# A change to a kernel

A Trainium2 kernel in raw Bass. Each change is traced through the code before it is run; then its result is given, and at the end why.

## The inputs

From the reference program:

~~~python
kernel_name = 'mk_adaln_d1_jaxref_r8_e23f24'
_drawn_inputs = setup_inputs
def setup_inputs(seed: int=0):
    np.random.seed(seed)
    _w = jnp.asarray
    def _L0_attn_setup():
        import jax, jax.numpy as jnp
        import numpy as np
        HIDDEN = 128
        B, S = (8, 256)
        key = jax.random.key(seed)
        k_in, k_w, k_b = jax.random.split(key, 3)
        inputs = jax.random.normal(k_in, (B, S, HIDDEN), dtype=jnp.float32)
        Wq = jax.random.normal(k_w, (HIDDEN, HIDDEN), dtype=jnp.float32) / np.sqrt(HIDDEN)
        bq = jax.random.normal(k_b, (HIDDEN,), dtype=jnp.float32) * 0.01
        return {'inputs': inputs, 'Wq': Wq, 'bq': bq}
    _L0_attn_in = _L0_attn_setup()
    def _L0_ffn_setup():
        import jax, jax.numpy as jnp
        import numpy as np
        B, S, H, FFN, E = (2, 256, 128, 512, 8)
        key = jax.random.key(seed)
        k0, k1, k2, k3 = jax.random.split(key, 4)
        return {'hidden_states': jax.random.normal(k0, (B, S, H), dtype=jnp.float32), 'Wr': jax.random.normal(k1, (H, E), dtype=jnp.float32) * 0.02, 'br': jnp.zeros((E,), dtype=jnp.float32), 'W1': jax.random.normal(k2, (E, H, FFN), dtype=jnp.float32) * 0.02, 'W2': jax.random.normal(k3, (E, FFN, H), dtype=jnp.float32) * 0.02}
    _L0_ffn_in = _L0_ffn_setup()
    _L0_c = _w((lambda *s: np.random.randn(*s).astype(np.float32) * 0.05)(16, 128))
    _L0_wmod = _w((lambda *s: np.random.randn(*s).astype(np.float32) * 0.05)(128, 6 * 128) * 128 ** (-0.5))
    _d = {'L0_attn_inputs': _L0_attn_in['inputs'], 'L0_attn_Wq': _L0_attn_in['Wq'], 'L0_attn_bq': _L0_attn_in['bq'], 'L0_ffn_Wr': _L0_ffn_in['Wr'], 'L0_ffn_br': _L0_ffn_in['br'], 'L0_ffn_W1': _L0_ffn_in['W1'], 'L0_ffn_W2': _L0_ffn_in['W2'], 'L0_c': _L0_c, 'L0_wmod': _L0_wmod}
    _x0 = _d['L0_attn_inputs']
    _d['L0_attn_inputs'] = jax.random.normal(jax.random.fold_in(jax.random.key(seed), 1), (16, 512, 128), dtype=_x0.dtype)
    del _x0
    return _d
def setup_inputs(seed=0):
    import zlib
    import numpy as np
    out = dict(_drawn_inputs(seed))
    spreads = {'L0_ffn_br': (0.0, 0.8)}
    factors = {'L0_attn_bq': 8.0, 'L0_ffn_Wr': 8.0, 'L0_ffn_W1': 7.475, 'L0_ffn_W2': 7.415}
    for name, (base, spread) in spreads.items():
        noise = np.random.default_rng([zlib.crc32(name.encode()), seed]).standard_normal(out[name].shape)
        drawn = base * np.exp(spread * noise) if base else spread * noise
        out[name] = jnp.asarray(drawn.astype(out[name].dtype))
    for name, factor in factors.items():
        out[name] = (out[name] * factor).astype(out[name].dtype)
    return out
~~~

## The kernel

This version passes the check below. Parts that the changes do not touch are left out, as marked.

~~~python
from collections import namedtuple
from contextlib import ExitStack
import concourse.bass as bass
from concourse import mybir
P = 128
F32 = mybir.dt.float32
F32R = mybir.dt.float32r
BF16 = mybir.dt.bfloat16
I32 = mybir.dt.int32
ALU = mybir.AluOpType
ACT = mybir.ActivationFunctionType
AX_X = mybir.AxisListType.X
EPS = 1e-5
PAYLOADS = 5
X_TILES = 6
Batch = namedtuple("Batch", "n p h q r x xr")
def batch_at(n):
    return Batch(n, n % 2, n // 2, n % PAYLOADS, n // PAYLOADS, n % X_TILES, n // X_TILES)
def adaln_block(nc, x_in, Wq, bq, Wr, br, W1, W2, c_in, wmod, out):
    B, S, H = x_in.shape
    E, _, F = W1.shape
    J = S // P
    KF = F // P
    N = B * S
    ROOT = float(H) ** -0.25
    ROW = 3 * H + 4
    ROW_X1, ROW_GATE, ROW_ID, ROW_PROB = H, 2 * H, 3 * H, 3 * H + 1
    TOK = 2 * P
    REGION = N + TOK
    FULL, HALVES = N // TOK, E - 1
    TILES = FULL + HALVES
    RING = 6
    EARLY = 2 * RING
    EARLY_AFTER = B - 6
    assert (EARLY_AFTER * S - E * (TOK - 1) + TOK - 1) // TOK >= EARLY
    REST = FULL - EARLY
    SEGS = 3 * E
    NO_TAIL = (N - E * (TOK - 1) + TOK - 1) // TOK
    assert EARLY + E <= NO_TAIL <= FULL
    assert H == P and J == 4 and F == 512
    rows_dram = nc.dram_tensor("sorted_rows", [E * REGION + TOK, ROW], F32).ap()
    gates_dram = nc.dram_tensor("stored_gates", [B, 2 * H], F32).ap()
    x_view = x_in.rearrange("b (p j) h -> b p (j h)", j=J)
    out_rows = out.rearrange("b s h -> (b s) h")
    with ExitStack() as ctx:
        def sb(name, shape, dt=F32):
            return ctx.enter_context(nc.sbuf_tensor(name, shape, dt))
        def sem(name):
            return ctx.enter_context(nc.semaphore(name))
        scores = [ctx.enter_context(nc.psum_tensor(f"scores{n}", [P, 512], F32)) for n in range(2)]
        flipped = [ctx.enter_context(nc.psum_tensor(f"flipped{n}", [P, 512], F32)) for n in range(2)]
        mixed = [ctx.enter_context(nc.psum_tensor(f"mixed{n}", [P, 512], F32)) for n in range(2)]
        side = [ctx.enter_context(nc.psum_tensor(f"side{n}", [P, 512], F32)) for n in range(2)]
        ident = sb("ident", [P, P])
        upper = sb("upper", [P, P], BF16)
        ones = sb("ones", [P, P], BF16)
        neg_half = sb("neg_half", [P, J])
        region_i = sb("region_i", [P, E + 1], I32)
        region = sb("region", [P, E + 1])
        order_i = sb("order_i", [P, E], I32)
        order = sb("order", [P, E])
        token_id = sb("token_id", [P, B * J], I32)
        tile_i = sb("tile_i", [1, TILES], I32)
        tile_no = sb("tile_no", [1, TILES])
        pad_rows = sb("pad_rows", [P, ROW])
        wq_sb = sb("wq_sb", [P, H])
        bq_sb = sb("bq_sb", [P, 1])
        bq_root = sb("bq_root", [P, 1])
        wr_sb = sb("wr_sb", [P, E])
        br_sb = sb("br_sb", [P, E])
        w1_parts = sb("w1_parts", [P, E, 2, F], F32R)
        up_slot = sb("up_slot", [P, 2, 2, F], F32R)
        down_slot = sb("down_slot", [P, 3, KF, H])
        w2_sb = sb("w2_sb", [P, E * F])
        cond = sb("cond", [B, H])
        cond_e = sb("cond_e", [B, H])
        cond_d = sb("cond_d", [B, H])
        cond_s = sb("cond_s", [B, H])
# ... lines 79 to 113 left out
        h2_t = sb("h2_t", [P, J * P])
        payload = sb("payload", [P, PAYLOADS, J, ROW])
        logit = sb("logit", [P, J * E])
# ... lines 117 to 223 left out
        attn_done = sem("attn_done")
        den_ready = sem("den_ready")
        x1_ready = sem("x1_ready")
        ln2_stats = sem("ln2_stats")
        ln2_moments = sem("ln2_moments")
        var2_ready = sem("var2_ready")
        rstd2_ready = sem("rstd2_ready")
        xn2_ready = sem("xn2_ready")
        xn2_flipped = sem("xn2_flipped")
        h2t_ready = sem("h2t_ready")
        logits_ready = sem("logits_ready")
        logit_ready = sem("logit_ready")
        logit_e_ready = sem("logit_e_ready")
        route_link = sem("route_link")
        probability_ready = sem("probability_ready")
        mask_ready = sem("mask_ready")
        places_ready = sem("places_ready")
        place_link = sem("place_link")
        slots_ready = sem("slots_ready")
        seen_ready = sem("seen_ready")
        ids_ready = sem("ids_ready")
        h2_flipped = sem("h2_flipped")
        h2_ready = sem("h2_ready")
        scattered = [sem(f"scattered{n}") for n in range(PAYLOADS)]
        counts_ready = sem("counts_ready")
        early_counted = sem("early_counted")
        early_link = sem("early_link")
        early_ready = sem("early_ready")
        plan_link = sem("plan_link")
        plan_ready = sem("plan_ready")
        half_plan_ready = sem("half_plan_ready")
# ... lines 255 to 265 left out
        gated_ready = sem("gated_ready")
# ... lines 267 to 269 left out
        def wait(eng, s, value):
            if value > 0:
                eng.wait_ge(s, value)
        def real(b):
            return 0 <= b.n < B
        def attention_slots(slot):
            for k in range(-2, B):
                slot(k)
        def ffn_slots(slot, first):
            for k in range(first, TILES + 1):
                slot(k)
        def real_tile(t):
            return 0 <= t < TILES
        HALF_TILES = range(TILES - 2 * HALVES + 1, TILES, 2)
        def parts(t):
            return 1 if t in HALF_TILES else 2
        def halves_till(t):
            return sum(n < t for n in HALF_TILES)
        def scattered_till(t):
            return sum(16 * parts(n) for n in range(t % RING, t, RING))
        W1_SPLITS = {k: range(k * E // 2, (k + 1) * E // 2) for k in range(2)}
        block = ctx.enter_context(nc.Block())
        @block.sync
        def _(sp):
            def row(b):
                return slice(b.n, b.n + 1)
            def load_x(b):
                if not real(b):
                    return
                wait(sp, x1_ready, J * (b.n - X_TILES + 1))
                sp.dma_start(x_tile[:, b.x:b.x + 1, :, :].rearrange("p b j h -> p b (j h)"),
                             x_view[row(b)].rearrange("b p f -> p b f")
                             ).then_inc(x_loaded[b.x], 16)
            def load_gate1(b):
                if not real(b):
                    return
                wait(sp, v_ready, b.n - 1)
                sp.dma_start(gate1[:, b.p:b.p + 1, :], gates_dram[row(b), 0:H].unsqueeze(0).to_broadcast([P, 1, H])
                             ).then_inc(gate1_loaded[b.p], 16)
            def load_gate2(b):
                if not real(b):
                    return
                wait(sp, scattered[b.q], 16 * J * b.r)
                sp.dma_start(payload[:, b.q, :, ROW_GATE:ROW_GATE + H],
                             gates_dram[row(b), H:2 * H].unsqueeze(1).to_broadcast([P, J, H])
                             ).then_inc(gate2_loaded[b.q], 16)
# ... lines 316 to 322 left out
            def slot(k):
                load_x(batch_at(k + 4))
                load_gate2(batch_at(k))
                load_gate1(batch_at(k + 2))
                if k == -1:
                    sp.dma_start(w1_parts[:, :, 1, :].bitcast(F32), W1.rearrange("e h f -> h e f")
                                 ).then_inc(w1_loaded, 16)
                if k == B - 6:
                    sp.dma_start(w2_sb[:].rearrange("p (e k h) -> p e k h", e=E, k=KF),
                                 W2.rearrange("e (k p) h -> p e k h", p=P)).then_inc(w2_loaded, 16)
            def tile_at(first):
                return rows_dram[bass.ds(first, TOK), :].rearrange("(u p) r -> p u r", p=P)
            def load_early(t):
                wait(sp, y_ready, t - RING + 1)
                first = sp.value_load(early_row[0:1, t:t + 1], min_val=0, max_val=E * REGION)
                sp.dma_start(rows[:, t % RING, :, :], tile_at(first)).then_inc(rows_loaded[t % RING], 16)
            def load(t):
                wait(sp, y_ready, t - RING + 1)
                if parts(t) == 1:
                    n = halves_till(t)
                    first = sp.value_load(half_row[0:1, n:n + 1], min_val=0, max_val=E * REGION)
                    sp.dma_start(rows[:, t % RING, 0, :], rows_dram[bass.ds(first, P), :]
                                 ).then_inc(rows_loaded[t % RING], 16)
                else:
                    n = t - EARLY - halves_till(t)
                    first = sp.value_load(tile_row[0:1, n:n + 1], min_val=0, max_val=E * REGION)
                    sp.dma_start(rows[:, t % RING, :, :], tile_at(first)).then_inc(rows_loaded[t % RING], 16)
            def pad(e):
                first = sp.value_load(tail_row[0:1, e:e + 1], min_val=0, max_val=(E - 1) * REGION + N)
                sp.dma_start(tile_at(first), pad_rows[:].unsqueeze(1).to_broadcast([P, 2, ROW])
                             ).then_inc(tails_filled, 16)
# ... lines 354 to 356 left out
            sp.dma_start(rows_dram[E * REGION:, :].rearrange("(u p) r -> p u r", p=P),
                         pad_rows[:].unsqueeze(1).to_broadcast([P, 2, ROW])).then_inc(tails_filled, 16)
            for k in range(B - 2, B):
                slot(k)
            for n in range(PAYLOADS):
                sp.wait_ge(scattered[n], 16 * J * ((EARLY_AFTER - n + PAYLOADS - 1) // PAYLOADS))
            sp.wait_ge(early_ready, 1)
            for t in range(RING):
# ... lines 365 to 371 left out
            for n in range(PAYLOADS):
                sp.wait_ge(scattered[n], 16 * J * ((B - n + PAYLOADS - 1) // PAYLOADS))
            for t in range(EARLY, TILES):
                if t == NO_TAIL:
# ... lines 376 to 384 left out
        def _(pe):
            pe.wait_ge(s_silu, 1)
            pe.wait_ge(s_consts, 1)
            nc.tensor.transpose(side[0][:, 0:B], silu[:], ident[0:B, 0:B]).then_inc(s_silu_tp, 1)
            pe.wait_ge(s_silu_t, 1)
            pe.wait_ge(s_small2, 16)
            for n, part in enumerate((0, 1, 3, 4)):
                last = nc.tensor.matmul(side[1][:, n * B:(n + 1) * B], wmod_sb[:, part * H:(part + 1) * H],
                                        silu_t[:], start=True, stop=True)
            last.then_inc(s_cols, 1)
            for n, part in enumerate((2, 5)):
                last = nc.tensor.matmul(mixed[1][0:B, n * H:(n + 1) * H], silu_t[:],
                                        wmod_sb[:, part * H:(part + 1) * H], start=True, stop=True)
            last.then_inc(s_rowsp, 1)
            def flip_xn(b):
                if not real(b):
                    return
                pe.wait_ge(xn_ready, b.n + 1)
                if b.n == 0:
                    pe.wait_ge(s_dve0, 6)
                wait(pe, v_ready, b.n)
                for j in range(J):
                    last = nc.tensor.transpose(side[1][:, j * P:(j + 1) * P], xn[:, j, :], ident[:])
                last.then_inc(xn_flipped, 1)
            def project(b):
                if not real(b):
                    return
                pe.wait_ge(h_ready, b.n + 1)
                if b.n == 0:
                    pe.wait_ge(s_small, 64)
                nc.tensor.matmul(side[1][:], wq_sb[:], h_t[:], start=True, stop=True).then_inc(q_projected, 1)
            def flip_v(b):
                if not real(b):
                    return
                pe.wait_ge(q_ready, b.n + 1)
                pe.wait_ge(q_hi_ready, b.n + 1)
                for j in range(J):
                    last = nc.tensor.transpose(side[1][:, j * P:(j + 1) * P],
                                               q_t[:, b.p, j * P:(j + 1) * P], ident[:])
                last.then_inc(v_flipped, 1)
            def score(b, j):
                if not real(b):
                    return
                if j == 0:
                    pe.wait_ge(q_split, b.n + 1)
                wait(pe, exp_done, J * b.n + j - 1)
                mine = slice(j * P, (j + 1) * P)
                o = scores[j % 2][:]
                nc.tensor.matmul(o, q_lo[:, b.p, mine], q_hi[:, b.p, :], start=True, stop=False)
                nc.tensor.matmul(o, q_hi[:, b.p, mine], q_lo[:, b.p, :], start=False, stop=False)
                nc.tensor.matmul(o, q_hi[:, b.p, mine], q_hi[:, b.p, :], start=False, stop=True
                                 ).then_inc(scores_ready, 1)
            def flip_probs(b, j):
                if not real(b):
                    return
                pe.wait_ge(exp_done, J * b.n + j + 1)
                wait(pe, probs_t_ready, J * b.n + j - 1)
                for k in range(J):
                    last = nc.tensor.transpose(flipped[j % 2][:, k * P:(k + 1) * P],
                                               probs[:, j % 2, k * P:(k + 1) * P], ident[:])
                last.then_inc(probs_flipped, 1)
            def mix(b, j):
                if not real(b):
                    return
                pe.wait_ge(probs_t_ready, J * b.n + j + 1)
                if j == 0:
                    pe.wait_ge(v_ready, b.n + 1)
                wait(pe, x1_ready, J * b.n + j - 1)
                for k in range(J):
                    last = nc.tensor.matmul(mixed[j % 2][:, 0:H], probs_t[:, j % 2, k * P:(k + 1) * P],
                                            v_sb[:, b.p, k, :], start=(k == 0), stop=(k == J - 1))
                last.then_inc(attn_done, 1)
            def flip_xn2(b):
                if not real(b):
                    return
                pe.wait_ge(xn2_ready, b.n + 1)
                if b.n > 0:
                    pe.wait_ge(place_link, 3 * (b.n - 1) + 1)
                for j in range(J):
                    last = nc.tensor.transpose(side[0][:, j * P:(j + 1) * P], xn2[:, j, :], ident[:])
                last.then_inc(xn2_flipped, 1)
            def router(b):
                if not real(b):
                    return
                pe.wait_ge(h2t_ready, b.n + 1)
                for j in range(J):
                    last = nc.tensor.matmul(side[0][:, j * E:(j + 1) * E], h2_t[:, j * P:(j + 1) * P],
                                            wr_sb[:], start=True, stop=True)
                last.then_inc(logits_ready, 1)
            def flip_h2(b):
                if not real(b):
                    return
                pe.wait_ge(logit_ready, b.n + 1)
                for j in range(J):
                    last = nc.tensor.transpose(side[0][:, j * P:(j + 1) * P], h2_t[:, j * P:(j + 1) * P],
                                               ident[:])
                last.then_inc(h2_flipped, 1)
            def places(b):
                if not real(b):
                    return
                pe.wait_ge(mask_ready, b.n + 1)
                pe.wait_ge(seen_ready, b.n + 1)
                pe.wait_ge(h2_ready, b.n + 1)
                if b.n == EARLY_AFTER:
                    nc.tensor.matmul(side[0][:, J * E:J * E + E], ones[:], seen[:], start=True, stop=True)
                o = side[0][:, 0:J * E].rearrange("p (j e) -> p j e", e=E)
                nc.tensor.matmul(o, upper[:], mask[:], start=True, stop=False)
                nc.tensor.matmul(o, ones[:], seen[:].unsqueeze(1).to_broadcast([P, J, E]),
                                 start=False, stop=False)
                for d in range(1, J):
                    last = nc.tensor.matmul(o[:, d:J, :], ones[:], mask[:, 0:J - d, :],
                                            start=False, stop=(d == J - 1))
                last.then_inc(places_ready, 1)
            def flip_rows(t):
                if not real_tile(t):
                    return
                pe.wait_ge(rows_loaded[t % RING], 16 * (t // RING + 1))
                if t == 0:
                    pe.wait_ge(v_ready, B)
                wait(pe, f_split, t)
                for u in range(parts(t)):
                    last = nc.tensor.transpose(side[1][:, u * P:(u + 1) * P], rows[:, t % RING, u, 0:H], ident[:])
                last.then_inc(f_flipped, 1)
            def up(t):
                if not real_tile(t):
                    return
                pe.wait_ge(f_split, t + 1)
                pe.wait_ge(up_filled, t + 1)
                if t == 0:
                    pe.wait_ge(exp_done, B * J)
                if t == 1:
                    pe.wait_ge(probs_t_ready, B * J)
                wait(pe, gelu_done, 2 * (t - 1))
                width = P * parts(t)
                chunks = 512 // width
                for f in range(KF):
                    bank = (scores, flipped)[t % 2][f // chunks]
                    o = bank[:, (f % chunks) * width:(f % chunks + 1) * width]
                    hi = up_slot[:, t % 2, 0, f * P:(f + 1) * P]
                    lo = up_slot[:, t % 2, 1, f * P:(f + 1) * P]
                    nc.tensor.matmul(o, hi, f_lo[:, t % 2, 0:width], start=True, stop=False)
                    nc.tensor.matmul(o, lo, f_hi[:, t % 2, 0:width], start=False, stop=False)
                    last = nc.tensor.matmul(o, hi, f_hi[:, t % 2, 0:width], start=False, stop=True)
                    if f % chunks == chunks - 1:
                        last.then_inc(up_done, chunks // 2)
            def down(t):
                if not real_tile(t):
                    return
                pe.wait_ge(gelu_done, 2 * (t + 1))
                pe.wait_ge(down_filled, t + 1)
                if t == 0:
                    pe.wait_ge(x1_ready, B * J)
                wait(pe, gated_ready, 2 * (t - 1))
                for u in range(parts(t)):
                    for f in range(KF):
                        last = nc.tensor.matmul(mixed[t % 2][:, u * H:(u + 1) * H],
                                                hidden[:, t % 2, f, u * P:(u + 1) * P],
                                                down_slot[:, t % 3, f, :], start=(f == 0), stop=(f == KF - 1))
                last.then_inc(down_done, 1)
            def slot(k):
                before2, before, now, after, after2 = (batch_at(k + d) for d in range(-2, 3))
# ... lines 546 to 549 left out
                project(after)
                if ending:
                    flip_rows(0)
                score(now, 2)
                router(before2)
                flip_probs(now, 1)
                mix(now, 0)
                score(now, 3)
                flip_v(after)
                flip_h2(before2)
                if ending:
                    flip_rows(1)
                flip_probs(now, 2)
                mix(now, 1)
                score(after, 0)
                flip_probs(now, 3)
                places(before2)
                if ending:
                    up(0)
# ... lines 569 to 571 left out
            attention_slots(slot)
            def ffn_slot(k):
                flip_rows(k + 2)
                up(k + 1)
                down(k)
            last_but_one, last_one = batch_at(B - 2), batch_at(B - 1)
            mix(last_one, 3)
            router(last_but_one)
            down(0)
            flip_h2(last_but_one)
            up(1)
            places(last_but_one)
            flip_rows(2)
            down(1)
            flip_xn2(last_one)
            up(2)
            router(last_one)
            flip_rows(3)
            down(2)
            flip_h2(last_one)
            up(3)
            places(last_one)
            flip_rows(4)
            down(3)
            pe.wait_ge(seen_ready, B + 1)
            nc.tensor.matmul(side[0][:, 0:E], ones[:], seen[:], start=True, stop=True).then_inc(counts_ready, 1)
            flip_rows(5)
            up(4)
            ffn_slots(ffn_slot, 4)
        @block.scalar
        def _(act):
# ... lines 603 to 605 left out
            act.dma_start(bq_sb[:], bq.rearrange("(p a) -> p a", a=1)).then_inc(s_small, 16)
            act.dma_start(wr_sb[:], Wr).then_inc(s_small, 16)
            act.dma_start(br_sb[:], br.rearrange("(a e) -> a e", a=1).to_broadcast([P, E])).then_inc(s_small, 16)
            def normalize1(b):
                if not real(b):
                    return
                act.wait_ge(offset1_ready, b.n + 1)
                act.wait_ge(x_loaded[b.x], 16 * (b.xr + 1))
                wait(act, xn_flipped, b.n)
                for j in range(J):
                    last = nc.scalar.activation(xn[:, j, :], x_tile[:, b.x, j, :], ACT.Identity,
                                                bias=offset1[:, b.p, j:j + 1], scale=rstd1[:, b.p, j:j + 1])
                last.then_inc(xn_ready, 1)
            def input_t(b):
                if not real(b):
                    return
                act.wait_ge(xn_flipped, b.n + 1)
                if b.n == 0:
                    act.wait_ge(s_dve0, 6)
                wait(act, q_projected, b.n)
                col = slice(b.n, b.n + 1)
                nc.scalar.activation(h_t[:], side[1][:], ACT.Identity, bias=shift1[:, col],
                                     scale=scale1[:, col]).then_inc(h_ready, 1)
# ... lines 629 to 642 left out
            def exps(b, j):
                if not real(b):
                    return
                act.wait_ge(max_found, J * b.n + j + 1)
                wait(act, probs_flipped, J * b.n + j - 1)
                wait(act, x1_ready, J * (b.n - 2) + j + 1)
                c = b.p * J + j
                nc.scalar.activation(probs[:, j % 2, :], scores[j % 2][:], ACT.Exp, bias=row_max[:, c:c + 1],
                                     accum_out=den[:, c:c + 1]).then_inc(exp_done, 1)
            def copy_probs(b, j):
                if not real(b):
                    return
                act.wait_ge(probs_flipped, J * b.n + j + 1)
                wait(act, attn_done, J * b.n + j - 1)
                nc.scalar.activation(probs_t[:, j % 2, :], flipped[j % 2][:], ACT.Copy).then_inc(probs_t_ready, 1)
            def router_input(b):
                if not real(b):
                    return
                act.wait_ge(xn2_flipped, b.n + 1)
                wait(act, h2_flipped, b.n)
                col = slice(b.n, b.n + 1)
                nc.scalar.activation(h2_t[:], side[0][:], ACT.Identity, bias=shift2[:, col],
                                     scale=scale2[:, col]).then_inc(h2t_ready, 1)
            def ffn_input(b):
                if not real(b):
                    return
                act.wait_ge(h2_flipped, b.n + 1)
                wait(act, scattered[b.q], 16 * J * b.r)
                nc.scalar.activation(payload[:, b.q, :, 0:H], side[0][:].rearrange("p (j h) -> p j h", j=J),
                                     ACT.Copy).then_inc(h2_ready, 1)
            def logit_exp(b):
                if not real(b):
                    return
                act.wait_ge(logit_ready, b.n + 1)
                nc.scalar.activation(logit_e[:], logit[:], ACT.Exp, scale=-1.0).then_inc(logit_e_ready, 1)
            def split_w1_hi(e):
                act.wait_ge(w1_loaded, 16)
                nc.scalar.activation(w1_parts[:, e, 0, :], w1_parts[:, e, 1, :].bitcast(F32), ACT.Copy).then_inc(w1_half, 1)
            def split_hi(t):
                if not real_tile(t):
                    return
                act.wait_ge(f_flipped, t + 1)
                wait(act, up_done, 2 * (t - 1))
                nc.scalar.activation(f_hi[:, t % 2, 0:P * parts(t)], side[1][:, 0:P * parts(t)], ACT.Copy).then_inc(f_hi_ready, 1)
            def gelu(t):
                if not real_tile(t):
                    return
                if parts(t) == 1:
                    act.wait_ge(up_done, 2 * t + 2)
                    act.wait_ge(down_done, t - 1)
                    nc.scalar.activation(hidden[:, t % 2, :, 0:P], (scores, flipped)[t % 2][0][:].rearrange(
                        "p (f t) -> p f t", f=KF), ACT.Gelu).then_inc(gelu_done, 2)
                    return
                for half in range(2):
                    act.wait_ge(up_done, 2 * t + half + 1)
                    if half == 0:
                        wait(act, down_done, t - 1)
                    nc.scalar.activation(hidden[:, t % 2, 2 * half:2 * half + 2, :].rearrange("p f t -> p (f t)"),
                                         (scores, flipped)[t % 2][half][:], ACT.Gelu).then_inc(gelu_done, 1)
            def slot(k):
                before2, before, now, after, after2 = (batch_at(k + d) for d in range(-2, 3))
                ending = k == B - 1
                exps(now, 1)
                copy_probs(now, 0)
                query(after)
                if ending:
                    split_hi(0)
                exps(now, 2)
                copy_probs(now, 1)
                logit_exp(before2)
                exps(now, 3)
                ffn_input(before2)
                if ending:
                    split_hi(1)
                copy_probs(now, 2)
                normalize1(after2)
                exps(after, 0)
                copy_probs(now, 3)
                if ending:
                    gelu(0)
                input_t(after2)
                router_input(before)
                for e in W1_SPLITS.get(k, ()):
                    split_w1_hi(e)
            attention_slots(slot)
            def ffn_slot(k):
                split_hi(k + 2)
                gelu(k + 1)
            last_but_one, last_one = batch_at(B - 2), batch_at(B - 1)
            logit_exp(last_but_one)
            ffn_input(last_but_one)
            gelu(1)
            split_hi(2)
            router_input(last_one)
            gelu(2)
            split_hi(3)
            logit_exp(last_one)
            ffn_input(last_one)
            gelu(3)
            split_hi(4)
            ffn_slots(ffn_slot, 3)
        @block.vector
        def _(dve):
            def ln1(b):
                if not real(b):
                    return
                wait(dve, x_loaded[b.x], 16 * (b.xr + 1))
                for j in range(J):
                    nc.vector.bn_stats(stats1[:, b.p, j, :], x_tile[:, b.x, j, :]).then_inc(ln1_stats, 1)
                for j in range(J):
                    wait(dve, ln1_stats, J * b.n + j + 1)
                    nc.vector.bn_aggr(moments1[:, b.p, j, :], stats1[:, b.p, j, :]).then_inc(ln1_moments, 1)
            def variance1(b):
                if not real(b):
                    return
                dve.wait_ge(ln1_moments, J * b.n + J)
                nc.vector.tensor_scalar_mul(neg_mean1[:, b.p, :], moments1[:, b.p, :, 0], -1.0)
                nc.vector.tensor_scalar_add(var1[:, b.p, :], moments1[:, b.p, :, 1], EPS).then_inc(var1_ready, 1)
# ... lines 761 to 793 left out
            def split_q(b):
                if not real(b):
                    return
                dve.wait_ge(q_hi_ready, b.n + 1)
                nc.vector.scalar_tensor_tensor(q_lo[:, b.p, :], q_t[:, b.p, :], ROOT, q_hi[:, b.p, :].bitcast(F32),
                                               ALU.mult, ALU.subtract).then_inc(q_split, 1)
            def values(b):
                if not real(b):
                    return
                dve.wait_ge(v_flipped, b.n + 1)
                dve.wait_ge(gate1_loaded[b.p], 16 * (b.h + 1))
                nc.vector.tensor_tensor(v_sb[:, b.p, :, :], side[1][:].rearrange("p (j h) -> p j h", j=J),
                                        gate1[:, b.p, :].unsqueeze(1).to_broadcast([P, J, H]), ALU.mult
                                        ).then_inc(v_ready, 1)
            def find_max(b, j):
                if not real(b):
                    return
                dve.wait_ge(scores_ready, J * b.n + j + 1)
                c = b.p * J + j
                nc.vector.tensor_reduce(row_max[:, c:c + 1], scores[j % 2][:], AX_X, ALU.max, negate=True
                                        ).then_inc(max_found, 1)
            def invert_den(b, pair):
                if not real(b):
                    return
                dve.wait_ge(exp_done, J * b.n + 2 * pair + 2)
                c = b.p * J + 2 * pair
                nc.vector.reciprocal(den_inv[:, c:c + 2], den[:, c:c + 2]).then_inc(den_ready, 1)
            def residual(b, j):
                if not real(b):
                    return
                if j == 0:
                    wait(dve, scattered[b.q], 16 * J * b.r)
                dve.wait_ge(den_ready, 2 * b.n + j // 2 + 1)
                dve.wait_ge(attn_done, J * b.n + j + 1)
                c = b.p * J + j
                nc.vector.scalar_tensor_tensor(payload[:, b.q, j, ROW_X1:ROW_X1 + H], mixed[j % 2][:, 0:H], den_inv[:, c:c + 1],
                                               x_tile[:, b.x, j, :], ALU.mult, ALU.add).then_inc(x1_ready, 1)
            def ln2_stats_of(b, j):
                if not real(b):
                    return
                wait(dve, x1_ready, J * b.n + j + 1)
                nc.vector.bn_stats(stats2[:, b.p, j, :], payload[:, b.q, j, ROW_X1:ROW_X1 + H]).then_inc(ln2_stats, 1)
            def ln2_moments_of(b, j):
                if not real(b):
                    return
                wait(dve, ln2_stats, J * b.n + j + 1)
                nc.vector.bn_aggr(moments2[:, b.p, j, :], stats2[:, b.p, j, :]).then_inc(ln2_moments, 1)
                if j == J - 1:
                    dve.wait_ge(ln2_moments, J * b.n + J)
                    nc.vector.tensor_scalar_add(var2[:, b.p, :], moments2[:, b.p, :, 1], EPS).then_inc(var2_ready, 1)
            def normalize2(b, js):
                if not real(b):
                    return
                dve.wait_ge(rstd2_ready, b.n + 1)
                wait(dve, xn2_flipped, b.n)
                for j in js:
                    last = nc.vector.tensor_scalar(xn2[:, j, :], payload[:, b.q, j, ROW_X1:ROW_X1 + H], moments2[:, b.p, j, 0:1],
                                                   rstd2[:, b.p, j:j + 1], ALU.subtract, ALU.mult)
                if js[-1] == J - 1:
                    last.then_inc(xn2_ready, 1)
            def add_bias(b):
                if not real(b):
                    return
                dve.wait_ge(logits_ready, b.n + 1)
                nc.vector.tensor_tensor(logit[:].rearrange("p (j e) -> p j e", e=E),
                                        side[0][:, 0:J * E].rearrange("p (j e) -> p j e", e=E),
                                        br_sb[:].unsqueeze(1).to_broadcast([P, J, E]), ALU.add
                                        ).then_inc(logit_ready, 1)
            def wide(a):
                return a.unsqueeze(2).to_broadcast([P, J, E])
            def choose(b, part):
                if not real(b):
                    return
                at_expert = logit_d[:].rearrange("p (j e) -> p j e", e=E)
                if part == 0:
                    dve.wait_ge(logit_e_ready, b.n + 1)
                    nc.vector.tensor_scalar_add(logit_d[:], logit_e[:], 1.0).then_inc(route_link, 1)
                else:
                    dve.wait_ge(route_link, 5 * b.n + part)
                if part == 1:
                    nc.vector.tensor_reduce(least_d[:], at_expert, AX_X, ALU.min).then_inc(route_link, 1)
                if part == 2:
                    nc.vector.tensor_tensor(at_max[:], at_expert, wide(least_d[:]), ALU.is_equal
                                            ).then_inc(route_link, 1)
                    wait(dve, scattered[b.q], 16 * J * b.r)
                    nc.vector.reciprocal(payload[:, b.q, :, ROW_PROB], least_d[:]).then_inc(probability_ready, 1)
                if part == 3:
                    nc.vector.tensor_tensor(ranked[:], at_max[:], order[:].unsqueeze(1).to_broadcast([P, J, E]),
                                            ALU.mult).then_inc(route_link, 1)
                if part == 4:
                    nc.vector.tensor_reduce(rank_max[:], ranked[:], AX_X, ALU.max).then_inc(route_link, 1)
                if part == 5:
                    nc.vector.tensor_tensor(mask[:], ranked[:], wide(rank_max[:]), ALU.is_equal
                                            ).then_inc(mask_ready, 1)
            def choose_slots(b, part):
# ... lines 889 to 902 left out
                if part == 2:
                    dve.wait_ge(place_link, 3 * b.n + 3)
                    wait(dve, scattered[b.q], 16 * J * b.r)
                    with nc.allow_low_precision("row numbers below 2^24 are exact"):
                        nc.vector.tensor_reduce(slots[:, b.q * J:(b.q + 1) * J], placed[:], AX_X, ALU.add
# ... lines 908 to 910 left out
            def load_offset(t):
                if t in offsets or not real_tile(t):
                    return
                n = halves_till(t)
                if t < EARLY:
                    mine = early_weights[0:1, t:t + 1]
                elif parts(t) == 1:
                    mine = half_weights[0:1, n:n + 1]
                else:
                    mine = tile_weights[0:1, t - EARLY - n:t - EARLY - n + 1]
                offsets[t] = dve.value_load(mine, min_val=0, max_val=(E - 1) * F)
            def fill_slots(t):
                if not real_tile(t):
                    return
                if t == EARLY:
                    dve.wait_ge(plan_ready, 1)
                if t == HALF_TILES[0]:
                    dve.wait_ge(half_plan_ready, 1)
                load_offset(t)
                w = offsets[t]
                wait(dve, up_done, 2 * (t - 1))
                nc.vector.tensor_copy(up_slot[:, t % 2, :, :].rearrange("p s f -> p (s f)"),
                                      w1_parts[:].rearrange("p e s f -> p (e s f)")[:, bass.ds(w * 2, 2 * F)]
                                      ).then_inc(up_filled, 1)
                wait(dve, down_done, t - 2)
                nc.vector.tensor_copy(down_slot[:, t % 3, :, :].rearrange("p f h -> p (f h)"),
                                      w2_sb[:, bass.ds(w, F)]).then_inc(down_filled, 1)
                if t + 1 not in (EARLY, HALF_TILES[0]):
                    load_offset(t + 1)
            def split_lo(t):
                if not real_tile(t):
                    return
                dve.wait_ge(f_hi_ready, t + 1)
                nc.vector.tensor_sub(f_lo[:, t % 2, 0:P * parts(t)], side[1][:, 0:P * parts(t)],
                                     f_hi[:, t % 2, 0:P * parts(t)].bitcast(F32)
                                     ).then_inc(f_split, 1)
            def finish(t):
                if not real_tile(t):
                    return
                r = t % RING
                dve.wait_ge(down_done, t + 1)
                n = parts(t)
                for u in range(n):
                    nc.vector.scalar_tensor_tensor(gated[:, t % 2, u, :], mixed[t % 2][:, u * H:(u + 1) * H],
                                                   rows[:, r, u, ROW_PROB:ROW_PROB + 1],
                                                   rows[:, r, u, ROW_GATE:ROW_GATE + H], ALU.mult, ALU.mult
                                                   ).then_inc(gated_ready, 2 // n)
                dve.wait_ge(gated_ready, 2 * (t + 1))
                wait(dve, y_scattered[r], scattered_till(t))
                nc.vector.tensor_copy(tokens[:, r, 0:n], rows[:, r, 0:n, ROW_ID].bitcast(I32)).then_inc(tokens_kept, 1)
                nc.vector.tensor_tensor(y_out[:, r, 0:n, :], gated[:, t % 2, 0:n, :],
                                        rows[:, r, 0:n, ROW_X1:ROW_X1 + H], ALU.add).then_inc(y_ready, 1)
            linked = [0]
            def early_step_of(ins):
                linked[0] += 1
                ins.then_inc(early_link, 1)
                dve.wait_ge(early_link, linked[0])
# ... lines 968 to 1066 left out
            def step(ins):
                done[0] += 1
                ins.then_inc(plan_link, 1)
                dve.wait_ge(plan_link, done[0])
# ... lines 1071 to 1140 left out
            def ffn_slot(k):
                fill_slots(k + 2)
                split_lo(k + 2)
                finish(k - 1)
# ... lines 1145 to 1153 left out
                choose(last_but_one, part)
            normalize2(last_one, (0, 1))
            normalize2(last_one, (2, 3))
            fill_slots(2)
            for part in range(3):
                choose_slots(last_but_one, part)
            split_lo(2)
            finish(0)
            fill_slots(3)
            add_bias(last_one)
            finish(1)
            split_lo(3)
            for part in range(6):
                choose(last_one, part)
            fill_slots(4)
            for part in range(3):
                choose_slots(last_one, part)
            split_lo(4)
            finish(2)
            fill_slots(5)
# ... lines 1174 to 1182 left out
        def _(pool):
            nc.gpsimd.memset(ident[:], 0.0).then_inc(s_pool, 1)
            nc.gpsimd.memset(upper[:], 1.0).then_inc(s_pool, 1)
            nc.gpsimd.memset(ones[:], 1.0)
# ... lines 1187 to 1197 left out
            nc.gpsimd.iota(pad_rows[:, ROW_ID:ROW].bitcast(I32), pattern=[[0, ROW - ROW_ID]], base=N,
                           channel_multiplier=0).then_inc(s_pad0, 2)
            nc.gpsimd.memset(payload[:, :, :, ROW_ID:ROW], 0.0).then_inc(s_pool, 1)
            pool.wait_ge(s_pool, 4)
            def invert1(b):
                if not real(b):
                    return
                pool.wait_ge(var1_ready, b.n + 1)
                nc.gpsimd.tensor_tensor(rstd1[:, b.p, :], var1[:, b.p, :], neg_half[:], ALU.pow
                                        ).then_inc(rstd1_ready, 1)
                pool.wait_ge(rstd1_ready, b.n + 1)
                nc.gpsimd.tensor_tensor(offset1[:, b.p, :], neg_mean1[:, b.p, :], rstd1[:, b.p, :], ALU.mult
                                        ).then_inc(offset1_ready, 1)
            def invert2(b):
                if not real(b):
                    return
                pool.wait_ge(var2_ready, b.n + 1)
                nc.gpsimd.tensor_tensor(rstd2[:, b.p, :], var2[:, b.p, :], neg_half[:], ALU.pow
                                        ).then_inc(rstd2_ready, 1)
            def token_ids(b):
                if not real(b):
                    return
                wait(pool, scattered[b.q], 16 * J * b.r)
                nc.gpsimd.tensor_copy(payload[:, b.q, :, ROW_ID].bitcast(I32), token_id[:, b.n * J:(b.n + 1) * J]
                                      ).then_inc(ids_ready, 1)
            def scatter(b):
# ... lines 1224 to 1228 left out
                pool.wait_ge(probability_ready, b.n + 1)
                pool.wait_ge(h2_ready, b.n + 1)
                for j in range(J):
                    c = b.q * J + j
                    nc.gpsimd.indirect_dma_start(
                        rows_dram, bass.IndirectOffsetOnAxis(ap=slots[:, c:c + 1], axis=0),
                        payload[:, b.q, j, :], None).then_inc(scattered[b.q], 16)
            def split_w1_lo(e):
                pool.wait_ge(w1_half, e + 1)
                nc.gpsimd.tensor_sub(w1_parts[:, e, 1, :], w1_parts[:, e, 1, :].bitcast(F32),
                                     w1_parts[:, e, 0, :].bitcast(F32)
                                     ).then_inc(w1_split, 1)
            def slot(k):
                before2, before, after2 = batch_at(k - 2), batch_at(k - 1), batch_at(k + 2)
                invert1(after2)
                invert2(before)
                token_ids(before2)
                for e in W1_SPLITS.get(k, ()):
                    split_w1_lo(e)
                scatter(before2)
            attention_slots(slot)
            def write_out(t):
                if not real_tile(t):
                    return
                wait(pool, y_ready, t + 1)
                for u in range(parts(t)):
                    nc.gpsimd.indirect_dma_start(
                        out_rows, bass.IndirectOffsetOnAxis(ap=tokens[:, t % RING, u:u + 1], axis=0),
                        y_out[:, t % RING, u, :], None, bounds_check=N - 1, oob_is_err=False
                    ).then_inc(y_scattered[t % RING], 16)
            def ffn_slot(k):
                write_out(k - 1)
# ... lines 1261 to 1267 left out
_INS = ["L0_attn_inputs", "L0_attn_Wq", "L0_attn_bq", "L0_ffn_Wr", "L0_ffn_br", "L0_ffn_W1", "L0_ffn_W2", "L0_c",
        "L0_wmod"]
def kernel(**inputs):
# ... lines 1271 to 1276 left out
    for name in _INS:
        a = _np.ascontiguousarray(inputs[name])
        arrays[f"in_{name}_dram"] = a
        args.append(nc.dram_tensor(f"in_{name}_dram", a.shape, _mybir.dt.from_np(a.dtype), kind="ExternalInput").ap())
    shape = arrays["in_L0_attn_inputs_dram"].shape
    args.append(nc.dram_tensor("out_0_dram", shape, _mybir.dt.float32, kind="ExternalOutput").ap())
# ... lines 1283 to 1286 left out
~~~

## The check

Each version is built for the chip and then run in the instruction-level simulator with its race detector on. The run must end, and the outputs must be finite and agree with the reference within bounds. A version can fail by a data race, a semaphore race, a deadlock, NaN or inf, wrong values, a read of memory that it has not written, or a refusal by the build. The simulator fills memory that was never written with NaN and refuses most reads of bytes that still belong to an earlier tile.

## Change 1, to the kernel above

~~~diff
--- before.py
+++ after.py
@@ -51,7 +51,8 @@
         flipped = [ctx.enter_context(nc.psum_tensor(f"flipped{n}", [P, 512], F32)) for n in range(2)]
         mixed = [ctx.enter_context(nc.psum_tensor(f"mixed{n}", [P, 512], F32)) for n in range(2)]
         side = [ctx.enter_context(nc.psum_tensor(f"side{n}", [P, 512], F32)) for n in range(2)]
-        ident = sb("ident", [P, P])
+        ident_wr = sb("ident_wr", [P, P + E])
+        ident = ident_wr[:, 0:P]
         upper = sb("upper", [P, P], BF16)
         ones = sb("ones", [P, P], BF16)
         neg_half = sb("neg_half", [P, J])
@@ -66,7 +67,7 @@
         wq_sb = sb("wq_sb", [P, H])
         bq_sb = sb("bq_sb", [P, 1])
         bq_root = sb("bq_root", [P, 1])
-        wr_sb = sb("wr_sb", [P, E])
+        wr_sb = ident_wr[:, P:P + E]
         br_sb = sb("br_sb", [P, E])
         w1_parts = sb("w1_parts", [P, E, 2, F], F32R)
         up_slot = sb("up_slot", [P, 2, 2, F], F32R)
@@ -231,7 +232,7 @@
         xn2_ready = sem("xn2_ready")
         xn2_flipped = sem("xn2_flipped")
         h2t_ready = sem("h2t_ready")
-        logits_ready = sem("logits_ready")
+        h2_routed = sem("h2_routed")
         logit_ready = sem("logit_ready")
         logit_e_ready = sem("logit_e_ready")
         route_link = sem("route_link")
@@ -242,7 +243,6 @@
         slots_ready = sem("slots_ready")
         seen_ready = sem("seen_ready")
         ids_ready = sem("ids_ready")
-        h2_flipped = sem("h2_flipped")
         h2_ready = sem("h2_ready")
         scattered = [sem(f"scattered{n}") for n in range(PAYLOADS)]
         counts_ready = sem("counts_ready")
@@ -287,6 +287,10 @@
             return sum(n < t for n in HALF_TILES)
         def scattered_till(t):
             return sum(16 * parts(n) for n in range(t % RING, t, RING))
+        def h2_bank(j):
+            if j == J - 1:
+                return mixed[1][:, 2 * H:3 * H + E]
+            return side[0][:, j * (H + E):(j + 1) * (H + E)]
         W1_SPLITS = {k: range(k * E // 2, (k + 1) * E // 2) for k in range(2)}
         block = ctx.enter_context(nc.Block())
         @block.sync
@@ -468,17 +472,9 @@
                     return
                 pe.wait_ge(h2t_ready, b.n + 1)
                 for j in range(J):
-                    last = nc.tensor.matmul(side[0][:, j * E:(j + 1) * E], h2_t[:, j * P:(j + 1) * P],
-                                            wr_sb[:], start=True, stop=True)
-                last.then_inc(logits_ready, 1)
-            def flip_h2(b):
-                if not real(b):
-                    return
-                pe.wait_ge(logit_ready, b.n + 1)
-                for j in range(J):
-                    last = nc.tensor.transpose(side[0][:, j * P:(j + 1) * P], h2_t[:, j * P:(j + 1) * P],
-                                               ident[:])
-                last.then_inc(h2_flipped, 1)
+                    last = nc.tensor.matmul(h2_bank(j), h2_t[:, j * P:(j + 1) * P], ident_wr[:],
+                                            start=True, stop=True)
+                last.then_inc(h2_routed, 1)
             def places(b):
                 if not real(b):
                     return
@@ -556,7 +552,6 @@
                 mix(now, 0)
                 score(now, 3)
                 flip_v(after)
-                flip_h2(before2)
                 if ending:
                     flip_rows(1)
                 flip_probs(now, 2)
@@ -578,7 +573,6 @@
             mix(last_one, 3)
             router(last_but_one)
             down(0)
-            flip_h2(last_but_one)
             up(1)
             places(last_but_one)
             flip_rows(2)
@@ -588,7 +582,6 @@
             router(last_one)
             flip_rows(3)
             down(2)
-            flip_h2(last_one)
             up(3)
             places(last_one)
             flip_rows(4)
@@ -659,17 +652,18 @@
                 if not real(b):
                     return
                 act.wait_ge(xn2_flipped, b.n + 1)
-                wait(act, h2_flipped, b.n)
+                wait(act, h2_routed, b.n)
                 col = slice(b.n, b.n + 1)
                 nc.scalar.activation(h2_t[:], side[0][:], ACT.Identity, bias=shift2[:, col],
                                      scale=scale2[:, col]).then_inc(h2t_ready, 1)
             def ffn_input(b):
                 if not real(b):
                     return
-                act.wait_ge(h2_flipped, b.n + 1)
+                act.wait_ge(h2_routed, b.n + 1)
                 wait(act, scattered[b.q], 16 * J * b.r)
-                nc.scalar.activation(payload[:, b.q, :, 0:H], side[0][:].rearrange("p (j h) -> p j h", j=J),
-                                     ACT.Copy).then_inc(h2_ready, 1)
+                nc.scalar.activation(payload[:, b.q, 0:J - 1, 0:H], side[0][:, 0:(J - 1) * (H + E)].rearrange(
+                    "p (j h) -> p j h", j=J - 1)[:, :, 0:H], ACT.Copy)
+                nc.scalar.activation(payload[:, b.q, J - 1, 0:H], h2_bank(J - 1)[:, 0:H], ACT.Copy).then_inc(h2_ready, 1)
             def logit_exp(b):
                 if not real(b):
                     return
@@ -854,10 +848,11 @@
             def add_bias(b):
                 if not real(b):
                     return
-                dve.wait_ge(logits_ready, b.n + 1)
-                nc.vector.tensor_tensor(logit[:].rearrange("p (j e) -> p j e", e=E),
-                                        side[0][:, 0:J * E].rearrange("p (j e) -> p j e", e=E),
-                                        br_sb[:].unsqueeze(1).to_broadcast([P, J, E]), ALU.add
+                dve.wait_ge(h2_routed, b.n + 1)
+                nc.vector.tensor_tensor(logit[:, 0:(J - 1) * E].rearrange("p (j e) -> p j e", e=E),
+                                        side[0][:, 0:(J - 1) * (H + E)].rearrange("p (j h) -> p j h", j=J - 1)[:, :, H:H + E],
+                                        br_sb[:].unsqueeze(1).to_broadcast([P, J - 1, E]), ALU.add)
+                nc.vector.tensor_tensor(logit[:, (J - 1) * E:J * E], h2_bank(J - 1)[:, H:H + E], br_sb[:], ALU.add
                                         ).then_inc(logit_ready, 1)
             def wide(a):
                 return a.unsqueeze(2).to_broadcast([P, J, E])
~~~

### Trace

1. The diff, hunk by hunk.
- `ident` becomes columns 0:128 of a new `ident_wr` [128, 136]; `wr_sb` becomes columns 128:136.
- `logits_ready` is renamed `h2_routed`; `h2_flipped` is removed.
- `h2_bank(j)`: j = 0, 1, 2 give `side[0]` columns 0:136, 136:272, 272:408; j = 3 gives `mixed[1]` columns 256:392.
- `router` now multiplies by `ident_wr[:]` into `h2_bank(j)` and increments `h2_routed`; `flip_h2` is deleted with its `pe.wait_ge(logit_ready, b.n + 1)`.
- Three hunks remove the `flip_h2` calls.
- `router_input` and `ffn_input` wait on `h2_routed`; `ffn_input` becomes two copies, from `side[0]` and from `mixed[1]`.
- `add_bias` waits on `h2_routed` and becomes two adds, from `side[0]` and from `mixed[1]`.

2. Are the new operands legal, and is the arithmetic kept? The stationary operand is `h2_t[:, j*128:(j+1)*128]`, [128, 128]. The moving operand is [128, 136] fp32. The output is 136 columns inside one 512-column tensor, ending at 408 and 392. The product `h2_t.T @ [I | Wr]` holds the transposed block in columns 0:128 and the logits in 128:136. The view `side[0][:, 0:408]` as (3, 136) matches `h2_bank(0..2)`. Each DVE add takes one PSUM input and one SBUF input. Shapes and indices agree.

3. Who writes `ident_wr` before its first read? `nc.gpsimd.memset(ident[:], 0.0)` covers columns 0:128, and `act.dma_start(wr_sb[:], Wr).then_inc(s_small, 16)` covers 128:136; the bytes are disjoint. PE passes `pe.wait_ge(s_consts, 1)` at its start and `pe.wait_ge(s_small, 64)` in `project` for batch 0, at k = -1. The first real `router` runs at k = 2, behind both waits. The lines that fill the diagonal are left out. All 136 columns are written in time as far as printed.

4. Which waits went with `flip_h2`? In the passing code the chain on `side[0]` was: `router`, then `add_bias` increments `logit_ready`, then `flip_h2` waits on it and increments `h2_flipped`, then `ffn_input` waits on that. This kept the DVE read of `side[0]` ahead of the ACT read. Now both readers wait on the same value:
- `dve.wait_ge(h2_routed, b.n + 1)` in `add_bias`
- `act.wait_ge(h2_routed, b.n + 1)` in `ffn_input`

Can ACT and DVE now read `side[0]` together? The Trainium skill, page "PSUM — Partial Sum Buffer", states that any two different engines on one bank and quadrant collide, reads against reads included, even at disjoint columns. So an order is needed.

5. The ACT queue supplies it. The printed ACT `slot` runs `logit_exp(before2)`, `exps(now, 3)`, `ffn_input(before2)`, and `logit_exp` has `act.wait_ge(logit_ready, b.n + 1)`. The tail also calls `logit_exp` before `ffn_input` for batches 14 and 15. `logit_ready` sits on the second add of `add_bias`, which reads `mixed[1]`; the first add carries no increment and precedes it on the DVE queue, a strict FIFO by the same page. Batch 0: `logit_ready` reaches 1, then `ffn_input(0)` issues. Batch 15: 16, likewise. `places` waits on `mask_ready` (downstream of `logit_ready`) and on `h2_ready`, so its write of `side[0]` follows both readers. The suspicion of step 4 is closed for `side[0]`, with the first add covered through queue order only.

6. The new tenant of `mixed[1]`. The bank already has users: `mix(b, j)` writes `mixed[j % 2][:, 0:H]` for j = 1, 3, and `residual(b, j)` reads it on DVE. Does `router`'s write to columns 256:392 stay apart from them? Slot k = 2 has now = 2, before = 1, before2 = 0. The printed PE order is `score(2, 2)`, `router(0)`, `flip_probs(2, 1)`, `mix(2, 0)`. The last earlier use of `mixed[1]` is `mix(1, 3)`, which by the tail's `mix(last_one, 3)` pattern lies in the left-out lines of this slot. Its reader is `residual(1, 3)`, which raises `x1_ready` to 8. `router(0)` waits only on `h2t_ready >= 1`, which comes from `router_input(0)` at the end of ACT slot 1. `score(2, 2)` waits on `exp_done >= 9`, from `exps(2, 0)`, whose `x1_ready` wait is 4·0 + 0 + 1 = 1. No printed wait puts `residual(1, 3)` before `router(0)`. A PE write and a DVE read of bank `mixed[1]` are then possibly unordered; the exact placement rests partly on left-out lines.

7. The readers of the routed block against the next `mix`. In slot 2, PE continues `mix(2, 0)`, `score(2, 3)`, `flip_v(3)`, `flip_probs(2, 2)`, `mix(2, 1)`, and `mix(2, 1)` writes `mixed[1][:, 0:128]` on all 128 partitions. Its waits:
- `probs_t_ready >= 4·2 + 1 + 1 = 10`, from `copy_probs(2, 1)`
- `x1_ready >= 8`, from `residual(1, 3)`
- inherited from `flip_probs(2, 2)`: `exp_done >= 11`, from `exps(2, 2)`, and `probs_t_ready >= 9`
- inherited from `score(2, 3)`: `exp_done >= 10`

In the ACT order `exps(now, 2)`, `copy_probs(now, 1)`, `logit_exp(before2)`, `exps(now, 3)`, `ffn_input(before2)`, every one of these producers that is on ACT comes before `ffn_input(0)`. So PE does not wait for ACT's read of `mixed[1][:, 256:384]`.

8. The reverse order: does `ffn_input(0)` wait for `mix(2, 1)`? That would need `attn_done >= 10` or a wait that traces to later PE work. The largest `attn_done` wait on ACT so far is in `copy_probs(2, 1)`: 8 + 1 − 1 = 8. `exps(2, 3)` waits on `max_found >= 12`, `probs_flipped >= 10` and `x1_ready >= 4`, all traced to PE work issued before `mix(2, 1)`. `logit_ready >= 1` traces to `router(0)`, also earlier. `h2_ready` is awaited on PE only in `places(before2)`, after `mix(now, 1)`. Neither direction is ordered: a PE write and an ACT read share one bank and all four quadrants, from printed lines alone.

9. Later trips. At k = 9, `mix(9, 1)` waits on `probs_t_ready >= 38` and `x1_ready >= 36`, and `ffn_input(7)` is again free of it. At k = 15 the pair is `mix(15, 1)` and `ffn_input(13)`.

10. The tail, B = 16. `down(t)` for odd t writes `mixed[1]` columns 0:256, disjoint from 256:392 but in the same bank. `router(15)` follows `down(1)` with `h2t_ready >= 16` as the only wait of its own, while `finish(1)` reads `mixed[1]` on DVE after `down_done >= 2`. That is another unguarded pair on the bank.

11. Values and deadlock. `start=True` clears the bank's written-bits, not its data, and matmuls run in program order, so no open `mix` or `down` group is cut by `router`. The routed columns survive `mix`. `h2_routed` counts one per batch, and the edits only drop or weaken waits, so no cycle appears.

12. Weighing. Operands, first writes, counts and values hold. The bytes touched in `mixed[1]` are disjoint, so the fault is a bank conflict, which the check counts as a data race. The pair of steps 7 and 8, `mix(2, 1)` against `ffn_input(0)`, is unordered by construction at k = 2; the pair of step 6 may be met slightly earlier and is of the same class. The forecast is a failure by PSUM bank conflict on `mixed[1]`.

Verdict before the run: it fails with a data race (chance of passing: 7 in 100).

### Result

The version failed with a data race.

~~~text
PsumBankConflict: PSUM bank conflict (core 0): DVE READ(mixed1) and the earlier PE WRITE(mixed1) both use PSUM bank 5, partitions 0-31, and nothing orders them: the earlier instruction is PE instruction #148 and engine DVE is only synchronized with PE instructions through #144.
Prior Instruction I-1074 :  PE Matmult out=[dt.float32@mixed1_set+256:[[512, 128], [1, 136]]] in=[dt.float32@ident_wr_set:[[136, 128], [1, 136]], dt.float32@h2_t_set+384:[[512, 128], [1, 128]]] start_tensor_calc=True stop_tensor_calc=True tile_size=(128, 128) tile_position=(0, 0)  update:S[h2_routed]++1
Current Instruction I-4926 : DVE TensorScalarPtr wait:S[attn_done]>=8 out=[dt.float32@payload_set+2844:[[7760, 128], [1, 128]]] in=[dt.float32@mixed1_set:[[512, 128], [1, 128]], dt.float32@den_inv_set+7:[[8, 128], [1, 1]], dt.float32@x_tile_set+896:[[3072, 128], [1, 128]]] op0=AluOpType.mult reverse0=False op1=AluOpType.add reverse1=False apply_transpose=False is_tensor_scalar_addr=False is_scalar_tensor_tensor=True is_tensor_tensor_scan=False negate_second_output=False  update:S[x1_ready]++1
~~~

## Trying a fix

Step 6 already found this pair. PE instruction #148 is `router(0)` at j = 3, writing `mixed1` from column 256; the DVE read is `residual(1, 3)` with `attn_done` >= 8. DVE is synchronized only through #144. Steps 7 to 10 name further pairs, so the routed data must leave `mixed[1]`; waits there risk cycles through left-out DVE lines.

~~~diff
--- before.py
+++ after.py
@@ -244,4 +244,5 @@
         seen_ready = sem("seen_ready")
         ids_ready = sem("ids_ready")
+        h2_flipped = sem("h2_flipped")
         h2_ready = sem("h2_ready")
         scattered = [sem(f"scattered{n}") for n in range(PAYLOADS)]
@@ -288,8 +289,9 @@
         def scattered_till(t):
             return sum(16 * parts(n) for n in range(t % RING, t, RING))
-        def h2_bank(j):
-            if j == J - 1:
-                return mixed[1][:, 2 * H:3 * H + E]
-            return side[0][:, j * (H + E):(j + 1) * (H + E)]
+        FUSED = (J - 1) * (H + E)
+        HEAD = 512 - FUSED
+        assert H - HEAD == (J - 1) * E
+        h2_blocks = side[0][:, 0:FUSED].rearrange("p (j h) -> p j h", j=J - 1)
+        h2_gaps = h2_blocks[:, :, H:H + E]
         W1_SPLITS = {k: range(k * E // 2, (k + 1) * E // 2) for k in range(2)}
         block = ctx.enter_context(nc.Block())
@@ -472,8 +474,18 @@
                     return
                 pe.wait_ge(h2t_ready, b.n + 1)
-                for j in range(J):
-                    last = nc.tensor.matmul(h2_bank(j), h2_t[:, j * P:(j + 1) * P], ident_wr[:],
-                                            start=True, stop=True)
-                last.then_inc(h2_routed, 1)
+                for j in range(J - 1):
+                    nc.tensor.matmul(side[0][:, j * (H + E):(j + 1) * (H + E)], h2_t[:, j * P:(j + 1) * P],
+                                     ident_wr[:], start=True, stop=True)
+                nc.tensor.matmul(side[0][:, FUSED:FUSED + E], h2_t[:, (J - 1) * P:J * P], wr_sb[:],
+                                 start=True, stop=True).then_inc(h2_routed, 1)
+            def flip_h2(b):
+                if not real(b):
+                    return
+                pe.wait_ge(logit_ready, b.n + 1)
+                nc.tensor.matmul(side[0][:, FUSED:512], h2_t[:, (J - 1) * P:J * P], ident_wr[:, 0:HEAD],
+                                 start=True, stop=True)
+                nc.tensor.matmul(h2_gaps, h2_t[:, (J - 1) * P:J * P],
+                                 ident_wr[:, HEAD:H].rearrange("p (j e) -> p j e", e=E),
+                                 start=True, stop=True).then_inc(h2_flipped, 1)
             def places(b):
                 if not real(b):
@@ -553,4 +565,5 @@
                 score(now, 3)
                 flip_v(after)
+                flip_h2(before2)
                 if ending:
                     flip_rows(1)
@@ -574,4 +587,5 @@
             router(last_but_one)
             down(0)
+            flip_h2(last_but_one)
             up(1)
             places(last_but_one)
@@ -583,4 +597,5 @@
             flip_rows(3)
             down(2)
+            flip_h2(last_one)
             up(3)
             places(last_one)
@@ -653,5 +668,5 @@
                     return
                 act.wait_ge(xn2_flipped, b.n + 1)
-                wait(act, h2_routed, b.n)
+                wait(act, h2_flipped, b.n)
                 col = slice(b.n, b.n + 1)
                 nc.scalar.activation(h2_t[:], side[0][:], ACT.Identity, bias=shift2[:, col],
@@ -660,9 +675,10 @@
                 if not real(b):
                     return
-                act.wait_ge(h2_routed, b.n + 1)
+                act.wait_ge(h2_flipped, b.n + 1)
                 wait(act, scattered[b.q], 16 * J * b.r)
-                nc.scalar.activation(payload[:, b.q, 0:J - 1, 0:H], side[0][:, 0:(J - 1) * (H + E)].rearrange(
-                    "p (j h) -> p j h", j=J - 1)[:, :, 0:H], ACT.Copy)
-                nc.scalar.activation(payload[:, b.q, J - 1, 0:H], h2_bank(J - 1)[:, 0:H], ACT.Copy).then_inc(h2_ready, 1)
+                nc.scalar.activation(payload[:, b.q, 0:J - 1, 0:H], h2_blocks[:, :, 0:H], ACT.Copy)
+                nc.scalar.activation(payload[:, b.q, J - 1, 0:HEAD], side[0][:, FUSED:512], ACT.Copy)
+                nc.scalar.activation(payload[:, b.q, J - 1, HEAD:H].rearrange("p (j e) -> p j e", e=E),
+                                     h2_gaps, ACT.Copy).then_inc(h2_ready, 1)
             def logit_exp(b):
                 if not real(b):
@@ -851,7 +867,7 @@
                 dve.wait_ge(h2_routed, b.n + 1)
                 nc.vector.tensor_tensor(logit[:, 0:(J - 1) * E].rearrange("p (j e) -> p j e", e=E),
-                                        side[0][:, 0:(J - 1) * (H + E)].rearrange("p (j h) -> p j h", j=J - 1)[:, :, H:H + E],
+                                        h2_gaps,
                                         br_sb[:].unsqueeze(1).to_broadcast([P, J - 1, E]), ALU.add)
-                nc.vector.tensor_tensor(logit[:, (J - 1) * E:J * E], h2_bank(J - 1)[:, H:H + E], br_sb[:], ALU.add
+                nc.vector.tensor_tensor(logit[:, (J - 1) * E:J * E], side[0][:, FUSED:FUSED + E], br_sb[:], ALU.add
                                         ).then_inc(logit_ready, 1)
             def wide(a):
~~~

Three blocks stay fused in `side[0]`, and `mixed[1]` returns to its old users. The last block overwrites the logits only after `logit_ready`: 104 columns after 408 and 24 in the three gaps fill 512 exactly. The waits on `h2_flipped` repeat the order of the passing kernel, tail included, so a new cycle is unlikely. What remains is the split access patterns, or a producer covered only through queue order. Chance of passing: 88 in 100.

The patched version passed the check.

The run bears out that `side[0]` can hold the routed data. The patch cures the fault and gives up a part of the change: `flip_h2` and `h2_flipped` return for the last block. "Steps 7 to 10 name further pairs" is false of step 10: `add_bias(last_one)` orders it. "must leave" is too strong, since waits could also order the bank; the cycle risk rested on left-out lines. The patched version was not run on a chip.

## Why change 1 failed

The message and the Trainium skill, "PSUM — Partial Sum Buffer", give the rule: two engines must not use one bank and quadrant at once, even at disjoint columns. Before the change `router` wrote `side[0]`, and on `mixed[1]` `mix` and `residual` were ordered by `attn_done` and the `x1_ready` wait in `mix`. The change put `router`'s last matmul on `mixed[1]` with no wait that orders it against `residual(1, 3)`, the pair that the message reports.

On a chip an overlap raises `PSUM_COLLISION` and corrupts reads, by that page (not run).

The trace in hindsight. Step 6 named the reported pair as only "possibly unordered", resting on left-out slot lines; the message settles it. Step 12 ranked the pair of steps 7 and 8 higher; the run stopped on step 6's pair, so theirs is not run. Their counts recount correctly. Step 8's tracing of `max_found >= 12` and `logit_ready >= 1` rested on the left-out DVE order, so "from printed lines alone" in step 8 claims too much.

Step 10 is false: "another unguarded pair". DVE runs `add_bias(last_one)`, with `h2_routed >= 16`, before `finish(1)`, so `router(15)` precedes that read. An open pair there is likely `ffn_input(last_one)` against `finish(1)` (not run). In the patched version no routed data reaches `mixed[1]`, so these pairs are gone.

To carry over. When a change puts a new matmul output into free columns of a PSUM bank already in use, check the new write and each new read against every other engine's access to that bank. Each pair that shares a quadrant needs an order; with disjoint columns either direction will do. Where an order is missing, add a wait or put the output in a bank whose order already covers it.
